# Start-up of the on-chip lookups: order of the constants, the queue that loads the hot ids, and how the first block of spread ids is moved out of PSUM

A Trainium2 kernel in raw Bass, reviewed for correctness before it was run.

## The reference

~~~python
import numpy as np
import jax
import jax.numpy as jnp
def _softmax(x, axis=-1):
    return jax.nn.softmax(x, axis=axis)
def _gelu(x):
    return jax.nn.gelu(x, approximate=True)
def _silu(x):
    return jax.nn.silu(x)
def _sigmoid(x):
    return jax.nn.sigmoid(x)
def _layernorm(x, axis=-1, eps=1e-05):
    m = jnp.mean(x, axis=axis, keepdims=True)
    v = jnp.var(x, axis=axis, keepdims=True)
    return (x - m) / jnp.sqrt(v + eps)
def _scatter_add(tgt, idx, src, axis=0):
    return tgt.at[idx].add(src)
def _segment_sum(src, seg, n):
    return jax.ops.segment_sum(src, seg, n)
kernel_name = 'mk_dlrm_tower_d1_rec_r8_35020c'
def setup_inputs(seed: int=0):
    np.random.seed(seed)
    _w = jnp.asarray
    def _rec_inputs():
        import jax
        import jax.numpy as jnp
        _tk = jax.random.key(seed)
        dense_ctx = jax.random.normal(jax.random.fold_in(_tk, 190), (512, 16), jnp.float32)
        ids = jnp.stack([jax.random.randint(jax.random.fold_in(_tk, 200 + f), (512,), 0, v, jnp.int32) for f, v in enumerate([12500, 125000, 1000, 12500, 12500, 125000, 1000, 1250, 125000, 1000, 1250, 125000, 12500, 125000, 12500, 1000, 1250, 125000, 1000, 12500, 1250, 12500, 1250, 1000, 1000, 1000, 12500, 1000, 12500, 12500, 1000, 1000, 12500, 1250, 1250, 12500, 12500, 1000, 12500])], axis=1)
        tbl_0 = 0.05 * jax.random.normal(jax.random.fold_in(_tk, 500 + 0), (12500, 32), jnp.float32)
        tbl_1 = 0.05 * jax.random.normal(jax.random.fold_in(_tk, 500 + 1), (125000, 32), jnp.float32)
        tbl_2 = 0.05 * jax.random.normal(jax.random.fold_in(_tk, 500 + 2), (1000, 32), jnp.float32)
        tbl_3 = 0.05 * jax.random.normal(jax.random.fold_in(_tk, 500 + 3), (12500, 32), jnp.float32)
        tbl_4 = 0.05 * jax.random.normal(jax.random.fold_in(_tk, 500 + 4), (12500, 32), jnp.float32)
        tbl_5 = 0.05 * jax.random.normal(jax.random.fold_in(_tk, 500 + 5), (125000, 32), jnp.float32)
        tbl_6 = 0.05 * jax.random.normal(jax.random.fold_in(_tk, 500 + 6), (1000, 32), jnp.float32)
        tbl_7 = 0.05 * jax.random.normal(jax.random.fold_in(_tk, 500 + 7), (1250, 32), jnp.float32)
        tbl_8 = 0.05 * jax.random.normal(jax.random.fold_in(_tk, 500 + 8), (125000, 32), jnp.float32)
        tbl_9 = 0.05 * jax.random.normal(jax.random.fold_in(_tk, 500 + 9), (1000, 32), jnp.float32)
        tbl_10 = 0.05 * jax.random.normal(jax.random.fold_in(_tk, 500 + 10), (1250, 32), jnp.float32)
        tbl_11 = 0.05 * jax.random.normal(jax.random.fold_in(_tk, 500 + 11), (125000, 32), jnp.float32)
        tbl_12 = 0.05 * jax.random.normal(jax.random.fold_in(_tk, 500 + 12), (12500, 32), jnp.float32)
        tbl_13 = 0.05 * jax.random.normal(jax.random.fold_in(_tk, 500 + 13), (125000, 32), jnp.float32)
        tbl_14 = 0.05 * jax.random.normal(jax.random.fold_in(_tk, 500 + 14), (12500, 32), jnp.float32)
        tbl_15 = 0.05 * jax.random.normal(jax.random.fold_in(_tk, 500 + 15), (1000, 32), jnp.float32)
        tbl_16 = 0.05 * jax.random.normal(jax.random.fold_in(_tk, 500 + 16), (1250, 32), jnp.float32)
        tbl_17 = 0.05 * jax.random.normal(jax.random.fold_in(_tk, 500 + 17), (125000, 32), jnp.float32)
        tbl_18 = 0.05 * jax.random.normal(jax.random.fold_in(_tk, 500 + 18), (1000, 32), jnp.float32)
        tbl_19 = 0.05 * jax.random.normal(jax.random.fold_in(_tk, 500 + 19), (12500, 32), jnp.float32)
        tbl_20 = 0.05 * jax.random.normal(jax.random.fold_in(_tk, 500 + 20), (1250, 32), jnp.float32)
        tbl_21 = 0.05 * jax.random.normal(jax.random.fold_in(_tk, 500 + 21), (12500, 32), jnp.float32)
        tbl_22 = 0.05 * jax.random.normal(jax.random.fold_in(_tk, 500 + 22), (1250, 32), jnp.float32)
        tbl_23 = 0.05 * jax.random.normal(jax.random.fold_in(_tk, 500 + 23), (1000, 32), jnp.float32)
        tbl_24 = 0.05 * jax.random.normal(jax.random.fold_in(_tk, 500 + 24), (1000, 32), jnp.float32)
        tbl_25 = 0.05 * jax.random.normal(jax.random.fold_in(_tk, 500 + 25), (1000, 32), jnp.float32)
        tbl_26 = 0.05 * jax.random.normal(jax.random.fold_in(_tk, 500 + 26), (12500, 32), jnp.float32)
        tbl_27 = 0.05 * jax.random.normal(jax.random.fold_in(_tk, 500 + 27), (1000, 32), jnp.float32)
        tbl_28 = 0.05 * jax.random.normal(jax.random.fold_in(_tk, 500 + 28), (12500, 32), jnp.float32)
        tbl_29 = 0.05 * jax.random.normal(jax.random.fold_in(_tk, 500 + 29), (12500, 32), jnp.float32)
        tbl_30 = 0.05 * jax.random.normal(jax.random.fold_in(_tk, 500 + 30), (1000, 32), jnp.float32)
        tbl_31 = 0.05 * jax.random.normal(jax.random.fold_in(_tk, 500 + 31), (1000, 32), jnp.float32)
        tbl_32 = 0.05 * jax.random.normal(jax.random.fold_in(_tk, 500 + 32), (12500, 32), jnp.float32)
        tbl_33 = 0.05 * jax.random.normal(jax.random.fold_in(_tk, 500 + 33), (1250, 32), jnp.float32)
        tbl_34 = 0.05 * jax.random.normal(jax.random.fold_in(_tk, 500 + 34), (1250, 32), jnp.float32)
        tbl_35 = 0.05 * jax.random.normal(jax.random.fold_in(_tk, 500 + 35), (12500, 32), jnp.float32)
        tbl_36 = 0.05 * jax.random.normal(jax.random.fold_in(_tk, 500 + 36), (12500, 32), jnp.float32)
        tbl_37 = 0.05 * jax.random.normal(jax.random.fold_in(_tk, 500 + 37), (1000, 32), jnp.float32)
        tbl_38 = 0.05 * jax.random.normal(jax.random.fold_in(_tk, 500 + 38), (12500, 32), jnp.float32)
        _rk = jax.random.fold_in(_tk, 7)
        W_top1 = 0.0363456 * jax.random.normal(jax.random.fold_in(_tk, 801), (757, 512), jnp.float32)
        W_top2 = 0.0441942 * jax.random.normal(jax.random.fold_in(_tk, 802), (512, 256), jnp.float32)
        W_top3 = 0.0625 * jax.random.normal(jax.random.fold_in(_tk, 803), (256, 1), jnp.float32)
        b_top1 = jnp.zeros((512,), jnp.float32)
        b_top2 = jnp.zeros((256,), jnp.float32)
        return (dense_ctx, ids, tbl_0, tbl_1, tbl_2, tbl_3, tbl_4, tbl_5, tbl_6, tbl_7, tbl_8, tbl_9, tbl_10, tbl_11, tbl_12, tbl_13, tbl_14, tbl_15, tbl_16, tbl_17, tbl_18, tbl_19, tbl_20, tbl_21, tbl_22, tbl_23, tbl_24, tbl_25, tbl_26, tbl_27, tbl_28, tbl_29, tbl_30, tbl_31, tbl_32, tbl_33, tbl_34, tbl_35, tbl_36, tbl_37, tbl_38, W_top1, b_top1, W_top2, b_top2, W_top3)
    dense_ctx, ids, tbl_0, tbl_1, tbl_2, tbl_3, tbl_4, tbl_5, tbl_6, tbl_7, tbl_8, tbl_9, tbl_10, tbl_11, tbl_12, tbl_13, tbl_14, tbl_15, tbl_16, tbl_17, tbl_18, tbl_19, tbl_20, tbl_21, tbl_22, tbl_23, tbl_24, tbl_25, tbl_26, tbl_27, tbl_28, tbl_29, tbl_30, tbl_31, tbl_32, tbl_33, tbl_34, tbl_35, tbl_36, tbl_37, tbl_38, W_top1, b_top1, W_top2, b_top2, W_top3 = _rec_inputs()
    def _L0_rec_setup():
        import jax, jax.numpy as jnp
        import numpy as np
        F = 39
        def _pair_indices(f):
            row, col = ([], [])
            for i in range(f - 1):
                for j in range(i + 1, f):
                    row.append(i)
                    col.append(j)
            return (np.array(row, np.int32), np.array(col, np.int32))
        ROW, COL = _pair_indices(F)
        key = jax.random.key(seed)
        k1, k2 = jax.random.split(key)
        B, k = (1024, 32)
        P = F * (F - 1) // 2
        inputs = jax.random.normal(k1, (B, F, k), dtype=jnp.float32)
        w = jax.random.normal(k2, (k, P, k), dtype=jnp.float32)
        return {'inputs': inputs, 'w': w}
    _L0_rec_all = _L0_rec_setup()
    _L0_rec_in = {k: v for k, v in _L0_rec_all.items() if k in ('w',)}
    del _L0_rec_all
    return {'dense_ctx': dense_ctx, 'ids': ids, 'tbl_0': tbl_0, 'tbl_1': tbl_1, 'tbl_2': tbl_2, 'tbl_3': tbl_3, 'tbl_4': tbl_4, 'tbl_5': tbl_5, 'tbl_6': tbl_6, 'tbl_7': tbl_7, 'tbl_8': tbl_8, 'tbl_9': tbl_9, 'tbl_10': tbl_10, 'tbl_11': tbl_11, 'tbl_12': tbl_12, 'tbl_13': tbl_13, 'tbl_14': tbl_14, 'tbl_15': tbl_15, 'tbl_16': tbl_16, 'tbl_17': tbl_17, 'tbl_18': tbl_18, 'tbl_19': tbl_19, 'tbl_20': tbl_20, 'tbl_21': tbl_21, 'tbl_22': tbl_22, 'tbl_23': tbl_23, 'tbl_24': tbl_24, 'tbl_25': tbl_25, 'tbl_26': tbl_26, 'tbl_27': tbl_27, 'tbl_28': tbl_28, 'tbl_29': tbl_29, 'tbl_30': tbl_30, 'tbl_31': tbl_31, 'tbl_32': tbl_32, 'tbl_33': tbl_33, 'tbl_34': tbl_34, 'tbl_35': tbl_35, 'tbl_36': tbl_36, 'tbl_37': tbl_37, 'tbl_38': tbl_38, 'W_top1': W_top1, 'b_top1': b_top1, 'W_top2': W_top2, 'b_top2': b_top2, 'W_top3': W_top3, 'L0_rec_w': _L0_rec_in['w']}
def reference(dense_ctx, ids, tbl_0, tbl_1, tbl_2, tbl_3, tbl_4, tbl_5, tbl_6, tbl_7, tbl_8, tbl_9, tbl_10, tbl_11, tbl_12, tbl_13, tbl_14, tbl_15, tbl_16, tbl_17, tbl_18, tbl_19, tbl_20, tbl_21, tbl_22, tbl_23, tbl_24, tbl_25, tbl_26, tbl_27, tbl_28, tbl_29, tbl_30, tbl_31, tbl_32, tbl_33, tbl_34, tbl_35, tbl_36, tbl_37, tbl_38, W_top1, b_top1, W_top2, b_top2, W_top3, L0_rec_w):
    import jax
    import jax.numpy as jnp
    def _L0_rec_ref(inputs, w):
        import jax, jax.numpy as jnp
        import numpy as np
        F = 39
        def _pair_indices(f):
            row, col = ([], [])
            for i in range(f - 1):
                for j in range(i + 1, f):
                    row.append(i)
                    col.append(j)
            return (np.array(row, np.int32), np.array(col, np.int32))
        ROW, COL = _pair_indices(F)
        p = inputs[:, ROW, :]
        q = inputs[:, COL, :]
        return jnp.einsum('bpc,apc,bpa->bp', p, w, q)
    e = jnp.stack([tbl_0[ids[:, 0]], tbl_1[ids[:, 1]], tbl_2[ids[:, 2]], tbl_3[ids[:, 3]], tbl_4[ids[:, 4]], tbl_5[ids[:, 5]], tbl_6[ids[:, 6]], tbl_7[ids[:, 7]], tbl_8[ids[:, 8]], tbl_9[ids[:, 9]], tbl_10[ids[:, 10]], tbl_11[ids[:, 11]], tbl_12[ids[:, 12]], tbl_13[ids[:, 13]], tbl_14[ids[:, 14]], tbl_15[ids[:, 15]], tbl_16[ids[:, 16]], tbl_17[ids[:, 17]], tbl_18[ids[:, 18]], tbl_19[ids[:, 19]], tbl_20[ids[:, 20]], tbl_21[ids[:, 21]], tbl_22[ids[:, 22]], tbl_23[ids[:, 23]], tbl_24[ids[:, 24]], tbl_25[ids[:, 25]], tbl_26[ids[:, 26]], tbl_27[ids[:, 27]], tbl_28[ids[:, 28]], tbl_29[ids[:, 29]], tbl_30[ids[:, 30]], tbl_31[ids[:, 31]], tbl_32[ids[:, 32]], tbl_33[ids[:, 33]], tbl_34[ids[:, 34]], tbl_35[ids[:, 35]], tbl_36[ids[:, 36]], tbl_37[ids[:, 37]], tbl_38[ids[:, 38]]], axis=1)
    z = _L0_rec_ref(e, L0_rec_w)
    z = z.reshape(z.shape[0], -1)
    h = jnp.concatenate([z, dense_ctx], axis=1)
    h = jnp.maximum(h @ W_top1 + b_top1, 0.0)
    h = jnp.maximum(h @ W_top2 + b_top2, 0.0)
    y = h @ W_top3
    return y
_drawn_inputs = setup_inputs
def setup_inputs(seed=0):
    import zlib
    import numpy as np
    out = dict(_drawn_inputs(seed))
    spreads = {'b_top1': (0.0, 0.1), 'b_top2': (0.0, 0.1)}
    factors = {}
    for name, (base, spread) in spreads.items():
        noise = np.random.default_rng([zlib.crc32(name.encode()), seed]).standard_normal(out[name].shape)
        drawn = base * np.exp(spread * noise) if base else spread * noise
        out[name] = jnp.asarray(drawn.astype(out[name].dtype))
    for name, factor in factors.items():
        out[name] = (out[name] * factor).astype(out[name].dtype)
    return out
~~~

## The kernel before

This version passed the check below.

~~~python
from contextlib import ExitStack
import numpy as np
import concourse.bass as bass
from concourse import mybir
ALU = mybir.AluOpType
ACT = mybir.ActivationFunctionType
BF16 = mybir.dt.bfloat16
F16 = mybir.dt.float16
F32 = mybir.dt.float32
I32 = mybir.dt.int32
U16 = mybir.dt.uint16
U8 = mybir.dt.uint8
P = 128
F = 39
K = 32
B = 512
NCHUNK = B // P
G = P // K
NBLK = -(-F // G)
NDENSE = 16
H1, H2 = 512, 256
M1, M2 = H1 // P, H2 // P
HALVES = [slice(0, B // 2), slice(B // 2, B)]
TABLE_ROWS = [12500, 125000, 1000, 12500, 12500, 125000, 1000, 1250, 125000, 1000, 1250, 125000, 12500,
              125000, 12500, 1000, 1250, 125000, 1000, 12500, 1250, 12500, 1250, 1000, 1000, 1000, 12500,
              1000, 12500, 12500, 1000, 1000, 12500, 1250, 1250, 12500, 12500, 1000, 12500]
HP = 125
LOOKED = [0, 1, 2, 4]
GATHERED = [J for J in range(NBLK) if J not in LOOKED]
NHOT = len(LOOKED)
SMALL = [f for f in range(F) if TABLE_ROWS[f] == 1000] + [f for f in range(F) if TABLE_ROWS[f] == 1250]
HOT_FIELDS = [SMALL[G * h:G * h + G] for h in range(NHOT)]
NSLICE = [TABLE_ROWS[fields[0]] // HP for fields in HOT_FIELDS]
assert all(TABLE_ROWS[f] == HP * n for fields, n in zip(HOT_FIELDS, NSLICE) for f in fields)
SLICE_BASE = [sum(NSLICE[:h]) for h in range(NHOT)]
ROW_SETS = sorted(set(NSLICE))
HOT_BUFS = 6
_rest = [f for f in range(F) if not any(f in fields for fields in HOT_FIELDS)]
BLOCKS = []
for _J in range(NBLK):
    if _J in LOOKED:
        BLOCKS.append(HOT_FIELDS[LOOKED.index(_J)])
    else:
        BLOCKS.append(_rest[:G])
        _rest = _rest[G:]
assert not _rest
FIELDS_IN = [len(fields) for fields in BLOCKS]
DIAGONAL = [[(0, 1), (0, 2), (1, 3)], [(2, 1), (3, 0), (3, 2)]]
LAST_DIAGONAL = [(2, 0), (0, 1), (1, 2)]
QUADS = []
for _J in range(NBLK):
    QUADS += [(_J, _I, FIELDS_IN[_J]) for _I in range(_J)]
    QUADS.append((_J, _J, 2 if FIELDS_IN[_J] == G else 1))
NQUAD = len(QUADS)
TILE_BASE = [sum(n for _, _, n in QUADS[:q]) for q in range(NQUAD + 1)]
NTILE = TILE_BASE[-1]
FIRST_QUAD = [min(q for q in range(NQUAD) if QUADS[q][0] == J) for J in range(NBLK)]
LAST_QUAD = [max(q for q in range(NQUAD) if QUADS[q][0] == J) for J in range(NBLK)]
W_BASE = [sum(J + 1 for J in range(_J)) for _J in range(NBLK + 1)]
WTILES = W_BASE[NBLK]
TBANKS = 6
XTILES = 12
RUNS, RUN_BANK, RUN_SLOT = [], [], []
for _q in range(NQUAD):
    _n = 2 if FIELDS_IN[QUADS[_q][0]] == G else 3
    for _i in range(0, QUADS[_q][2], _n):
        _k = sum(FIELDS_IN[QUADS[_run[0]][0]] == FIELDS_IN[QUADS[_q][0]] for _run in RUNS)
        RUNS.append((_q, _i, min(_n, QUADS[_q][2] - _i)))
        RUN_BANK.append(_n * (_k % (TBANKS // _n)))
        RUN_SLOT.append(_n * (_k % (XTILES // _n)))
NRUN = len(RUNS)
RUN_OF_TILE = [p for p, (_, _, n) in enumerate(RUNS) for _ in range(n)]
FIRST_TILE = [TILE_BASE[q] + i for q, i, _ in RUNS]
def run_ahead(p, at):
    return max([i + 1 for i in range(p) if at[i] < at[p] + RUNS[p][2] and at[p] < at[i] + RUNS[i][2]], default=0)
ZTILES = P // G
ZM = ZTILES // G
NZ = -(-NTILE // ZTILES)
ROUNDS = [[0, 1], [2, 3], [4]]
SEL_LAG = 2
KEEP_LEAD = {J: 1 if J in (6, 7, 8) else 3 for J in GATHERED}
PACE = 1
Z_LAG = 2
PAUSE = 256
WARM = [2, 2]
def sources(q):
    J, I, n = QUADS[q]
    if I < J:
        return [[(r, c) for c in range(G)] for r in range(n)]
    if FIELDS_IN[J] == G:
        return DIAGONAL
    return [LAST_DIAGONAL]
def source_rows(q, i):
    J, I, n = QUADS[q]
    if I < J:
        return slice(K * i, K * i + K)
    return slice(P // n * i, P // n * i + P // n)
def w_tile(q):
    J, I, _ = QUADS[q]
    return W_BASE[J] + I
def pair_of(a, b):
    i, j = min(a, b), max(a, b)
    return i * (2 * F - i - 1) // 2 + (j - i - 1)
def z_row(t, r):
    return (t // ZTILES) * P + (t % G) * K + (t % ZTILES // G) * G + r
_taken = {(TILE_BASE[q] + i, c) for q in range(NQUAD) for i, tile in enumerate(sources(q)) for _, c in tile}
_free = [z_row(t, c) for t in range(NTILE) for c in range(G) if (t, c) not in _taken]
DENSE_ROWS = []
while len(DENSE_ROWS) < NDENSE // 2:
    _a, _b = _free[:2]
    if _a // P == _b // P:
        DENSE_ROWS.append((min(_a, _b), abs(_a - _b)))
    _free = _free[2 if _a // P == _b // P else 1:]
DENSE_BLOCKS = sorted({first // P for first, _ in DENSE_ROWS})
def plan():
    steps, done = [], 0
    early = [(m, n) for n in range(len(ROUNDS)) for m in range(M1)]
    since = 0
    def sums(upto, exact):
        nonlocal done
        end = TILE_BASE[upto + 1] if upto >= 0 else 0
        while done < end and (exact or end - done >= G - done % G):
            n = min(G - done % G, end - done)
            steps.append(("sums", done, n))
            done += n
            if done % ZTILES == 0 or done == NTILE:
                steps.append(("z", (done - 1) // ZTILES, sum(s[0] == "sums" for s in steps)))
    def there(zb):
        names = [s[:2] for s in steps]
        return ("z", zb) in names and sum(s[0] == "quad" for s in names[names.index(("z", zb)):]) > Z_LAG
    steps += [("ids", 0), ("lower", 0), ("ids", 1), ("hot", 0, 0, 8), ("look", 0, 0, 3), ("lower", 1), ("ids", 2),
              ("look", 0, 3, 8), ("keep", 0), ("lower", 2), ("ids", 3), ("hot", 1, 0, 8), ("look", 1, 0, 8),
              ("lower", 3), ("keep", 1), ("hot", 2, 0, 8), ("look", 2, 0, 8), ("keep", 2), ("hot", 3, 0, 4),
              ("quad", 0), ("look", 3, 0, 2), ("hot", 3, 4, 6), ("quad", 1), ("look", 3, 2, 4), ("hot", 3, 6, 8),
              ("quad", 2), ("look", 3, 4, 6), ("hot", 3, 8, 10), ("quad", 3), ("look", 3, 6, 10), ("keep", 4),
              ("keep", 3)]
    sums(1, True)
    for q in range(4, NQUAD):
        J = QUADS[q][0]
        steps.append(("quad", q))
        since += 1
        for T in GATHERED[1:]:
            if q == FIRST_QUAD[T] - KEEP_LEAD[T]:
                steps.append(("keep", T))
        if early and since >= PACE and all(there(zb) for zb in ROUNDS[early[0][1]]):
            steps.append(("early", *early.pop(0)))
            since = 0
        sums(q - SEL_LAG, False)
        sums(q - SEL_LAG - 1, True)
    sums(NQUAD - 2, True)
    steps += [("early", *e) for e in early]
    sums(NQUAD - 1, True)
    return steps
PLAN = plan()
TURNS = [s[1] for s in PLAN if s[0] == "keep"]
SUMS = [s for s in PLAN if s[0] == "sums"]
EARLY = [s[1:] for s in PLAN if s[0] == "early"]
SUMS_THROUGH = [next(i + 1 for i, s in enumerate(SUMS) if s[1] + s[2] >= FIRST_TILE[p] + RUNS[p][2])
                for p in range(NRUN)]
assert sorted(TURNS) == list(range(NBLK))
assert [T for T in TURNS if T in LOOKED] == LOOKED and [T for T in TURNS if T in GATHERED] == GATHERED
def turns(J):
    return TURNS.index(J) + 1
def lay_out_weights(w, W_top1):
    wst = np.zeros((G, K, WTILES, G, K), w.dtype)
    w1 = np.zeros((NZ * P, H1), W_top1.dtype)
    for q, (J, I, n) in enumerate(QUADS):
        for i, tile in enumerate(sources(q)):
            for src, c in tile:
                a, b = BLOCKS[J][src], BLOCKS[I][c]
                block = w[:, pair_of(a, b), :]
                wst[src, :, w_tile(q), c, :] = block if a > b else block.T
                w1[z_row(TILE_BASE[q] + i, c)] = W_top1[pair_of(a, b)]
    for i, (first, step) in enumerate(DENSE_ROWS):
        w1[first:first + step + 1:step] = W_top1[F * (F - 1) // 2 + 2 * i:][:2]
    return wst.reshape(P, WTILES * P), w1
def dlrm_tower(nc, tables, hot_tables, ids, hot_ids, dense_t, wst, w1, w2, columns, y):
    with ExitStack() as ctx:
        def sb(name, shape, dt=F32):
            return ctx.enter_context(nc.sbuf_tensor(name, shape, dt))
        def sem(name):
            return ctx.enter_context(nc.semaphore(name))
        ids_sb = sb("ids_sb", [P, NCHUNK * F], I32)
        ident = sb("ident", [P, P])
        sel = sb("sel", [P, ZM, K])
        gathered = {J: sb(f"gathered{J}", [P, NCHUNK, P]) for J in GATHERED}
        eT = sb("eT", [P, NBLK, B])
        w_sb = sb("w_sb", [P, WTILES, P])
        prod = sb("prod", [P, XTILES, B])
        row_int = {n: sb(f"row_int{n}", [P, n], I32) for n in ROW_SETS}
        row_of = {n: sb(f"row_of{n}", [P, n]) for n in ROW_SETS}
        hot_ids_sb = sb("hot_ids_sb", [NHOT * G, B], I32)
        ids16 = sb("ids16", [NHOT * G, B], F16)
        spread = sb("spread", [NHOT * G, NHOT * G, HP], F16)
        ids_half = [sb(f"ids_half{h}", [P, G, B], F16) for h in range(NHOT)]
        tabs = sb("tabs", [P, G * K * sum(NSLICE)])
        tab = [tabs[:, G * K * SLICE_BASE[h]:G * K * (SLICE_BASE[h] + NSLICE[h])].rearrange("p (f c) -> p f c", f=G)
               for h in range(NHOT)]
        upper = [tab[h].bitcast(BF16) for h in range(NHOT)]
        bytes_of = [tab[h].bitcast(U8) for h in range(NHOT)]
        lower = [[sb(f"lower{i}_{h}", [P, G, NSLICE[h] * K], BF16) for h in range(NHOT)] for i in range(2)]
        hot = [sb(f"hot{i}", [P, G, B], BF16) for i in range(HOT_BUFS)]
        columns_sb = sb("columns_sb", [P, M1 + 2 * M2])
        b1_sb = columns_sb[:, 0:M1]
        b2_sb = columns_sb[:, M1:M1 + M2]
        w3_sb = columns_sb[:, M1 + M2:]
        w1_sb = sb("w1_sb", [P, NZ, H1])
        w2_sb = sb("w2_sb", [P, M1, H2])
        z_sb = sb("z_sb", [P, NZ, B])
        pause = sb("pause", [P, PAUSE])
        h_early = [tabs[:, M1 * B * i:M1 * B * (i + 1)].rearrange("p (m b) -> p m b", m=M1) for i in range(2)]
        h1_sum = [prod[:, m, :] for m in range(M1)]
        h1_sb = [prod[:, M1 + m, :] for m in range(M1)]
        h2_sb = [prod[:, 2 * M1 + m, :] for m in range(M2)]
        y_sb = prod[:, 2 * M1 + M2, 0:P]
        ps = ctx.enter_context(nc.psum_tensor("ps", [P, 8, B], F32))
        z_ps, side_ps = ps[:, 6, :], ps[:, 7, :]
        look_ps = [[ps[:, bank, :] for bank in banks] for banks in [(0, 1), (2, 3), (0, 1), (6, 7)]]
        ids_ps = [ps[0:HP, bank:bank + G, :] for bank in (0, 4, 4, 4)]
        h1_ps = [[ps[:, bank, of] for bank in banks] for of, banks in zip(HALVES, [(1, 5, 2, 3), (0, 4, 7, 6)])]
        h2_ps = [[ps[:, bank, of] for bank in banks] for of, banks in zip(HALVES, [(1, 5), (2, 3)])]
        y_ps = [ps[2 * K * i:2 * K * i + K + 1, bank, 0:P] for i, bank in enumerate((0, 4))]
        y_rows = [y_sb[2 * K * i:2 * K * i + K + 1, :] for i in range(len(HALVES))]
        ids_in = sem("ids_in")
        hot_ids_in = sem("hot_ids_in")
        tab_in = [sem(f"tab_in{h}") for h in range(NHOT)]
        w_in = [sem(f"w_in{J}") for J in range(NBLK)]
        mlp_in = sem("mlp_in")
        consts_zero = sem("consts_zero")
        consts_made = sem("consts_made")
        pad_zeroed = sem("pad_zeroed")
        warm_zeroed = sem("warm_zeroed")
        rows_numbered = sem("rows_numbered")
        rows_made = sem("rows_made")
        ids16_made = sem("ids16_made")
        spread_made = sem("spread_made")
        ids_spread = sem("ids_spread")
        ids_half_made = sem("ids_half_made")
        lower_made = sem("lower_made")
        hot_made = sem("hot_made")
        hot_used = sem("hot_used")
        rows_in = {J: sem(f"rows_in{J}") for J in GATHERED}
        paused = sem("paused")
        turned = sem("turned")
        eT_made = sem("eT_made")
        t_made = sem("t_made")
        multiplied = sem("multiplied")
        summed = sem("summed")
        z_kept = sem("z_kept")
        dense_in = {zb: sem(f"dense_in{zb}") for zb in DENSE_BLOCKS}
        early_made = sem("early_made")
        early_kept = sem("early_kept")
        early_added = sem("early_added")
        h1_made = sem("h1_made")
        h1_added = sem("h1_added")
        h1_kept = sem("h1_kept")
        h2_made = sem("h2_made")
        h2_kept = sem("h2_kept")
        y_made = sem("y_made")
        y_kept = sem("y_kept")
        y_out = sem("y_out")
        mlp_loads = [(w1_sb[:, :, :], w1.rearrange("(k p) n -> p k n", p=P)),
                     (w2_sb[:, :, :], w2.rearrange("(k p) n -> p k n", p=P)),
                     (columns_sb[:, :], columns)]
        tab_pieces = [(0, 112), (112, HP)]
        hot_block = [(h, c) for h in range(NHOT) for c in range(NSLICE[h])]
        def wait_z(engine, zb):
            engine.wait_ge(z_kept, zb + 1)
            if zb in DENSE_BLOCKS:
                engine.wait_ge(dense_in[zb], 16 * sum(first // P == zb for first, _ in DENSE_ROWS))
        block = ctx.enter_context(nc.Block())
        @block.sync
        def _(sp):
            def load_table(h):
                for a, b in tab_pieces:
                    sp.dma_start(tab[h][a:b, :, :].rearrange("p f c -> p (f c)"),
                                 hot_tables[h][a:b, :]).then_inc(tab_in[h], 16)
            def load_w(J):
                a, b = W_BASE[J], W_BASE[J + 1]
                sp.dma_start(w_sb[:, a:b, :].rearrange("p t c -> p (t c)"),
                             wst[:, P * a:P * b]).then_inc(w_in[J], 16)
            sp.dma_start(ids_sb[:, :], ids).then_inc(ids_in, 16)
            sp.dma_start(hot_ids_sb[:, :], hot_ids).then_inc(hot_ids_in, 16)
            load_table(0)
            load_table(1)
            load_table(2)
            for J in range(3):
                load_w(J)
            load_table(3)
            for J in range(3, NBLK):
                load_w(J)
            for dst, src in mlp_loads:
                sp.dma_start(dst, src).then_inc(mlp_in, 16)
            for step in PLAN:
                if step[0] == "z" and step[1] in DENSE_BLOCKS:
                    sp.wait_ge(z_kept, step[1] + 1)
                    for i, (first, row_step) in enumerate(DENSE_ROWS):
                        if first // P == step[1]:
                            p = first % P
                            sp.dma_start(z_sb[p:p + row_step + 1:row_step, step[1], :],
                                         dense_t[2 * i:2 * i + 2, :]).then_inc(dense_in[step[1]], 16)
            sp.wait_ge(y_kept, len(HALVES))
            sp.dma_start(y.rearrange("(g b) o -> g (b o)", b=P), y_sb[0:P:K, :]).then_inc(y_out, 16)
            sp.wait_ge(y_out, 16)
        @block.gpsimd
        def _(pool):
            pool.memset(ident[:, :], 0.0).then_inc(consts_zero, 1)
            pool.memset(sel[:, :, :], 1.0).then_inc(consts_zero, 1)
            for n in ROW_SETS:
                pool.iota(row_int[n][:, :], pattern=[[1, n]], base=0, channel_multiplier=n).then_inc(rows_numbered, 1)
            pool.wait_ge(consts_zero, 2)
            pool.affine_select(out=ident[:, :], in_=ident[:, :], compare_op=ALU.not_equal, fill=1.0, base=0,
                               pattern=[[-1, P]], channel_multiplier=1).then_inc(consts_made, 1)
            pool.affine_select(out=sel[:, :, :], in_=sel[:, :, :], compare_op=ALU.is_ge, fill=0.0, base=0,
                               pattern=[[P, ZM], [-K, K]], channel_multiplier=1).then_inc(consts_made, 1)
            pool.wait_ge(consts_made, 2)
            pool.affine_select(out=sel[:, :, :], in_=sel[:, :, :], compare_op=ALU.is_ge, fill=0.0, base=K - 1,
                               pattern=[[-P, ZM], [K, K]], channel_multiplier=-1).then_inc(consts_made, 1)
            pool.wait_ge(ids_in, 16)
            fields = [(J, r) for J in GATHERED for r in range(FIELDS_IN[J])]
            pauses = 0
            for J, r in fields:
                f = BLOCKS[J][r]
                for b in range(NCHUNK):
                    pool.indirect_dma_start(
                        gathered[J][:, b, K * r:K * r + K], None, tables[f],
                        bass.IndirectOffsetOnAxis(ap=ids_sb[:, F * b + f:F * b + f + 1], axis=0),
                    ).then_inc(rows_in[J], 16)
                    if pauses:
                        pool.wait_ge(paused, pauses)
                    if (J, r, b) != (*fields[-1], NCHUNK - 1):
                        pool.memset(pause[:, :], 0.0).then_inc(paused, 1)
                        pauses += 1
            for i, (m, n) in enumerate(EARLY):
                if n > 0:
                    pool.wait_ge(early_kept, i + 1)
                    if n > 1:
                        pool.wait_ge(early_added, i - 2 * M1 + 1)
                    pool.tensor_tensor(h_early[0][:, m, :], h_early[0][:, m, :], h_early[1][:, m, :],
                                       ALU.add).then_inc(early_added, 1)
        @block.scalar
        def _(act):
            act.wait_ge(hot_ids_in, 16)
            act.activation(ids16[:, :], hot_ids_sb[:, :], ACT.Copy).then_inc(ids16_made, 1)
            act.wait_ge(rows_numbered, len(ROW_SETS))
            for n in ROW_SETS:
                act.activation(row_of[n][:, :], row_int[n][:, :], ACT.Copy).then_inc(rows_made, 1)
            for step in PLAN:
                if step[0] == "ids":
                    h = step[1]
                    act.wait_ge(ids_spread, h + 1)
                    act.activation(ids_half[h][0:HP, :, :], ids_ps[h], ACT.Copy).then_inc(ids_half_made, 1)
                elif step[0] == "lower":
                    h = step[1]
                    act.wait_ge(tab_in[h], 16 * len(tab_pieces))
                    for i in range(2):
                        act.activation(lower[i][h][0:HP, :, :], bytes_of[h][0:HP, :, 1 - i::4], ACT.Copy,
                                       scale=256.0 if i == 0 else 1.0).then_inc(lower_made, 1)
                elif step[0] == "keep":
                    J = step[1]
                    n = K * FIELDS_IN[J]
                    if J in LOOKED:
                        h = LOOKED.index(J)
                        act.wait_ge(hot_used, SLICE_BASE[h] + NSLICE[h])
                        words = eT[:, J, :]
                        act.activation(words.bitcast(BF16)[:, 1::2], look_ps[h][0], ACT.Copy)
                        act.activation(words.bitcast(U16)[:, 0::2], look_ps[h][1], ACT.Copy).then_inc(eT_made, 1)
                    else:
                        act.wait_ge(turned, GATHERED.index(J) + 1)
                        act.activation(eT[0:n, J, :], side_ps[0:n, :], ACT.Copy).then_inc(eT_made, 1)
                elif step[0] == "z":
                    act.wait_ge(summed, step[2])
                    if step[1] < NZ - 1:
                        act.activation(z_sb[:, step[1], :], z_ps, ACT.Copy).then_inc(z_kept, 1)
                    else:
                        for of in HALVES:
                            act.activation(z_sb[:, step[1], of], z_ps[:, of], ACT.Copy).then_inc(z_kept, 1)
                elif step[0] == "early":
                    m, n = step[1:]
                    i = EARLY.index((m, n))
                    act.wait_ge(early_made, i + 1)
                    if n == 0:
                        act.wait_ge(mlp_in, 16 * len(mlp_loads))
                        act.wait_ge(lower_made, 2 * NHOT)
                        act.wait_ge(hot_used, len(hot_block))
                        act.activation(h_early[0][:, m, :], side_ps, ACT.Identity,
                                       bias=b1_sb[:, m:m + 1]).then_inc(early_kept, 1)
                    else:
                        if n > 1:
                            act.wait_ge(early_added, i - 2 * M1 + 1)
                        act.activation(h_early[1][:, m, :], side_ps, ACT.Copy).then_inc(early_kept, 1)
            for i, of in enumerate(HALVES):
                for m in range(M1):
                    act.wait_ge(h1_added, M1 * i + m + 1)
                    act.activation(h1_sb[m][:, of], h1_sum[m][:, of], ACT.Relu).then_inc(h1_kept, 1)
            for i, of in enumerate(HALVES):
                for m in range(M2):
                    act.wait_ge(h2_made, M2 * i + m + 1)
                    act.activation(h2_sb[m][:, of], h2_ps[i][m], ACT.Relu, bias=b2_sb[:, m:m + 1]).then_inc(h2_kept, 1)
            for i, of in enumerate(HALVES):
                act.wait_ge(y_made, i + 1)
                act.activation(y_rows[i], y_ps[i], ACT.Copy).then_inc(y_kept, 1)
        @block.vector
        def _(dve):
            dve.memset(prod[0:K, 0, :], 0.0).then_inc(warm_zeroed, 1)
            n = K * FIELDS_IN[NBLK - 1]
            dve.memset(eT[n:P, NBLK - 1, :], 0.0).then_inc(pad_zeroed, 1)
            dve.wait_ge(consts_made, 3)
            dve.tensor_copy(spread[:, :, :], ident[0:NHOT * G, 0:NHOT * G].rearrange("p (f o) -> p f o", o=1)
                            .broadcast_to([NHOT * G, NHOT * G, HP])).then_inc(spread_made, 1)
            for step in PLAN:
                if step[0] == "hot":
                    h, c0, c1 = step[1:]
                    if c0 == 0:
                        dve.wait_ge(rows_made, len(ROW_SETS))
                        dve.wait_ge(ids_half_made, h + 1)
                    for c in range(c0, c1):
                        n = SLICE_BASE[h] + c
                        if n >= HOT_BUFS:
                            dve.wait_ge(hot_used, n - HOT_BUFS + 1)
                        dve.tensor_scalar(hot[n % HOT_BUFS][0:HP, :, :], ids_half[h][0:HP, :, :],
                                          row_of[NSLICE[h]][0:HP, c:c + 1], None, ALU.is_equal).then_inc(hot_made, 1)
                elif step[0] == "quad":
                    q = step[1]
                    J, I, _ = QUADS[q]
                    for p in range(NRUN):
                        if RUNS[p][0] != q:
                            continue
                        n = RUNS[p][2]
                        dve.wait_ge(t_made, p + 1)
                        if q == FIRST_QUAD[J]:
                            dve.wait_ge(eT_made, turns(J))
                        if run_ahead(p, RUN_SLOT):
                            dve.wait_ge(summed, SUMS_THROUGH[run_ahead(p, RUN_SLOT) - 1])
                        s, x = RUN_BANK[p], RUN_SLOT[p]
                        dve.tensor_tensor(prod[:, x:x + n, :], ps[:, s:s + n, :],
                                          eT[:, I:I + 1, :].broadcast_to([P, n, B]), ALU.mult).then_inc(multiplied, 1)
            for i, of in enumerate(HALVES):
                for m in range(M1):
                    dve.wait_ge(h1_made, M1 * i + m + 1)
                    if i == 0 and m == 0:
                        dve.wait_ge(early_kept, len(EARLY))
                        dve.wait_ge(early_added, M1 * (len(ROUNDS) - 1))
                        dve.wait_ge(summed, len(SUMS))
                    dve.tensor_tensor(h1_sum[m][:, of], h1_ps[i][m], h_early[0][:, m, of],
                                      ALU.add).then_inc(h1_added, 1)
        @block.tensor
        def _(pe):
            side_used = [(eT_made, turns(LOOKED[-1]))]
            def side_free():
                while side_used:
                    pe.wait_ge(*side_used.pop())
            def keep_warm(bank, n):
                zeros = prod[0:K, 0, :]
                for _ in range(n):
                    pe.matmul(ps[:, bank, 0:B // 2], zeros[:, 0:P], zeros[:, 0:B // 2], start=True, stop=True)
            pe.wait_ge(warm_zeroed, 1)
            keep_warm(2, WARM[0])
            pe.wait_ge(consts_made, 3)
            pe.wait_ge(ids16_made, 1)
            pe.wait_ge(spread_made, 1)
            for step in PLAN:
                if step[0] == "ids":
                    h = step[1]
                    if h > 1:
                        pe.wait_ge(ids_half_made, h)
                    for r in range(G):
                        mm = pe.matmul(ids_ps[h][:, r, :], spread[:, G * h + r, :], ids16[:, :], start=True, stop=True)
                    mm.then_inc(ids_spread, 1)
                    if h == 1:
                        pe.wait_ge(ids_half_made, 1)
                        keep_warm(2, WARM[1])
                elif step[0] == "look":
                    h, c0, c1 = step[1:]
                    if c0 == 0:
                        pe.wait_ge(tab_in[h], 16 * len(tab_pieces))
                        pe.wait_ge(lower_made, 2 * (h + 1))
                        if h == 2:
                            pe.wait_ge(eT_made, turns(LOOKED[0]))
                    for c in range(c0, c1):
                        n = SLICE_BASE[h] + c
                        pe.wait_ge(hot_made, n + 1)
                        first, last = c == 0, c == NSLICE[h] - 1
                        for r in range(G):
                            pe.matmul(look_ps[h][0][K * r:K * r + K, :],
                                      upper[h][0:HP, r, 2 * K * c + 1:2 * K * c + 2 * K:2],
                                      hot[n % HOT_BUFS][0:HP, r, :], start=first, stop=last)
                        for i in range(2):
                            for r in range(G):
                                mm = pe.matmul(look_ps[h][1][K * r:K * r + K, :],
                                               lower[i][h][0:HP, r, K * c:K * c + K],
                                               hot[n % HOT_BUFS][0:HP, r, :],
                                               start=(first and i == 0), stop=(last and i == 1))
                        mm.then_inc(hot_used, 1)
                elif step[0] == "keep" and step[1] in GATHERED:
                    J = step[1]
                    n = K * FIELDS_IN[J]
                    pe.wait_ge(rows_in[J], 16 * FIELDS_IN[J] * NCHUNK)
                    side_free()
                    for b in range(NCHUNK):
                        mm = pe.transpose(side_ps[0:n, P * b:P * b + P], gathered[J][:, b, 0:n], ident[:, :])
                    mm.then_inc(turned, 1)
                    side_used.append((eT_made, turns(J)))
                elif step[0] == "quad":
                    q = step[1]
                    J, I, nt = QUADS[q]
                    if q == FIRST_QUAD[J]:
                        pe.wait_ge(eT_made, turns(J))
                        pe.wait_ge(w_in[J], 16)
                        if J == NBLK - 1:
                            pe.wait_ge(pad_zeroed, 1)
                    if q == 0:
                        pe.wait_ge(ids_half_made, NHOT)
                        pe.wait_ge(eT_made, turns(2))
                    for p in range(NRUN):
                        if RUNS[p][0] != q:
                            continue
                        _, first, n = RUNS[p]
                        if run_ahead(p, RUN_BANK):
                            pe.wait_ge(multiplied, run_ahead(p, RUN_BANK))
                        for i in range(first, first + n):
                            rows = source_rows(q, i)
                            mm = pe.matmul(ps[:, RUN_BANK[p] + i - first, :], w_sb[rows, w_tile(q), :],
                                           eT[rows, J, :], start=True, stop=True)
                        mm.then_inc(t_made, 1)
                elif step[0] == "sums":
                    for t in range(step[1], step[1] + step[2]):
                        p = RUN_OF_TILE[t]
                        u = t % ZTILES
                        if t == step[1] or p != RUN_OF_TILE[t - 1]:
                            pe.wait_ge(multiplied, p + 1)
                        if t == 0:
                            pe.wait_ge(eT_made, turns(4))
                        elif u == 0:
                            pe.wait_ge(z_kept, t // ZTILES)
                        mm = pe.matmul(z_ps[K * (u % G):K * (u % G) + K, :], sel[:, u // G, :],
                                       prod[:, RUN_SLOT[p] + t - FIRST_TILE[p], :],
                                       start=(u < G), stop=(u >= ZTILES - G or t >= NTILE - G))
                    mm.then_inc(summed, 1)
                elif step[0] == "early":
                    m, n = step[1:]
                    side_free()
                    if n == 0:
                        pe.wait_ge(mlp_in, 16 * len(mlp_loads))
                    for zb in ROUNDS[n]:
                        wait_z(pe, zb)
                        mm = pe.matmul(side_ps, w1_sb[:, zb, P * m:P * m + P], z_sb[:, zb, :],
                                       start=(zb == ROUNDS[n][0]), stop=(zb == ROUNDS[n][-1]))
                    mm.then_inc(early_made, 1)
                    side_used.append((early_kept, EARLY.index((m, n)) + 1))
            for i, of in enumerate(HALVES):
                for m in range(M1):
                    if m == 0:
                        pe.wait_ge(z_kept, NZ + i)
                    if i == 0 and m == 0:
                        wait_z(pe, NZ - 1)
                        pe.wait_ge(multiplied, NRUN)
                        side_free()
                    pe.matmul(h1_ps[i][m], w1_sb[:, NZ - 1, P * m:P * m + P], z_sb[:, NZ - 1, of],
                              start=True, stop=True).then_inc(h1_made, 1)
            for i, of in enumerate(HALVES):
                for k in range(M1):
                    pe.wait_ge(h1_kept, M1 * i + k + 1)
                    if k == 0:
                        pe.wait_ge(h1_added, M1 * (i + 1))
                    for m in range(M2):
                        mm = pe.matmul(h2_ps[i][m], w2_sb[:, k, P * m:P * m + P], h1_sb[k][:, of],
                                       start=(k == 0), stop=(k == M1 - 1))
                        if k == M1 - 1:
                            mm.then_inc(h2_made, 1)
            for i, of in enumerate(HALVES):
                for k in range(M2):
                    pe.wait_ge(h2_kept, M2 * i + k + 1)
                    for c in range(2):
                        g = 2 * i + c
                        mm = pe.matmul(ps[K * g:K * g + 1, 4 * i, 0:P], w3_sb[:, k:k + 1],
                                       h2_sb[k][:, P * g:P * g + P], start=(k == 0), stop=(k == M2 - 1))
                mm.then_inc(y_made, 1)
def kernel(**inputs):
    import concourse.bacc as bacc
    from concourse.bass_utils import run_bass_kernel_spmd
    a = {k: np.asarray(v) for k, v in inputs.items()}
    wst, w1 = lay_out_weights(a["L0_rec_w"], a["W_top1"])
    gathered_fields = [f for J in GATHERED for f in BLOCKS[J]]
    arrays = {f"tbl_{f}": np.ascontiguousarray(a[f"tbl_{f}"]) for f in gathered_fields}
    for h, fields in enumerate(HOT_FIELDS):
        arrays[f"hot_{h}"] = np.concatenate([a[f"tbl_{f}"].reshape(HP, -1) for f in fields], axis=1)
    arrays["ids"] = np.ascontiguousarray(a["ids"].reshape(NCHUNK, P, F).transpose(1, 0, 2).reshape(P, -1))
    arrays["hot_ids"] = np.ascontiguousarray(a["ids"].T[[f for fields in HOT_FIELDS for f in fields]])
    arrays["dense_t"] = np.ascontiguousarray(a["dense_ctx"].T)
    arrays["wst"], arrays["w1"] = wst, w1
    arrays["w2"] = np.ascontiguousarray(a["W_top2"])
    arrays["columns"] = np.concatenate(
        [a[n].reshape(-1, P).T for n in ("b_top1", "b_top2", "W_top3")], axis=1)
    nc = bacc.Bacc("TRN2", target_bir_lowering=False, num_devices=1)
    ap = {name: nc.dram_tensor(name, v.shape, mybir.dt.from_np(v.dtype), kind="ExternalInput").ap()
          for name, v in arrays.items()}
    y = nc.dram_tensor("y", (B, 1), F32, kind="ExternalOutput").ap()
    dlrm_tower(nc, {f: ap[f"tbl_{f}"] for f in gathered_fields}, [ap[f"hot_{h}"] for h in range(NHOT)],
               *(ap[n] for n in ("ids", "hot_ids", "dense_t", "wst", "w1", "w2", "columns")), y)
    r = run_bass_kernel_spmd(nc, [arrays], core_ids=[0])
    return r.results[0]["y"]
~~~

## The change

The change shortens the path from launch to the first one-hot compare. The hot ids are loaded from the ScalarE queue instead of waiting behind the SP loads. The identity is finished before `sel`, so VectorE can build `spread` after one constant, and TensorE waits for `sel` only at its first sum. The first block of spread ids is signalled per matmul and evacuated by two engines: ScalarE takes fields 0, 1 and 3, VectorE takes field 2. `halves_of` restates the counts of `ids_half_made` for the two extra increments.

~~~diff
--- before.py
+++ after.py
@@ -160,8 +160,10 @@
 assert sorted(TURNS) == list(range(NBLK))
 assert [T for T in TURNS if T in LOOKED] == LOOKED and [T for T in TURNS if T in GATHERED] == GATHERED
 def turns(J):
     return TURNS.index(J) + 1
+def halves_of(h):
+    return h + 3
 def lay_out_weights(w, W_top1):
     wst = np.zeros((G, K, WTILES, G, K), w.dtype)
     w1 = np.zeros((NZ * P, H1), W_top1.dtype)
     for q, (J, I, n) in enumerate(QUADS):
@@ -279,9 +281,8 @@
                 a, b = W_BASE[J], W_BASE[J + 1]
                 sp.dma_start(w_sb[:, a:b, :].rearrange("p t c -> p (t c)"),
                              wst[:, P * a:P * b]).then_inc(w_in[J], 16)
             sp.dma_start(ids_sb[:, :], ids).then_inc(ids_in, 16)
-            sp.dma_start(hot_ids_sb[:, :], hot_ids).then_inc(hot_ids_in, 16)
             load_table(0)
             load_table(1)
             load_table(2)
             for J in range(3):
@@ -304,14 +305,15 @@
             sp.wait_ge(y_out, 16)
         @block.gpsimd
         def _(pool):
             pool.memset(ident[:, :], 0.0).then_inc(consts_zero, 1)
-            pool.memset(sel[:, :, :], 1.0).then_inc(consts_zero, 1)
+            pool.wait_ge(consts_zero, 1)
+            pool.affine_select(out=ident[:, :], in_=ident[:, :], compare_op=ALU.not_equal, fill=1.0, base=0,
+                               pattern=[[-1, P]], channel_multiplier=1).then_inc(consts_made, 1)
             for n in ROW_SETS:
                 pool.iota(row_int[n][:, :], pattern=[[1, n]], base=0, channel_multiplier=n).then_inc(rows_numbered, 1)
+            pool.memset(sel[:, :, :], 1.0).then_inc(consts_zero, 1)
             pool.wait_ge(consts_zero, 2)
-            pool.affine_select(out=ident[:, :], in_=ident[:, :], compare_op=ALU.not_equal, fill=1.0, base=0,
-                               pattern=[[-1, P]], channel_multiplier=1).then_inc(consts_made, 1)
             pool.affine_select(out=sel[:, :, :], in_=sel[:, :, :], compare_op=ALU.is_ge, fill=0.0, base=0,
                                pattern=[[P, ZM], [-K, K]], channel_multiplier=1).then_inc(consts_made, 1)
             pool.wait_ge(consts_made, 2)
             pool.affine_select(out=sel[:, :, :], in_=sel[:, :, :], compare_op=ALU.is_ge, fill=0.0, base=K - 1,
@@ -339,18 +341,25 @@
                     pool.tensor_tensor(h_early[0][:, m, :], h_early[0][:, m, :], h_early[1][:, m, :],
                                        ALU.add).then_inc(early_added, 1)
         @block.scalar
         def _(act):
+            act.dma_start(hot_ids_sb[:, :], hot_ids).then_inc(hot_ids_in, 16)
             act.wait_ge(hot_ids_in, 16)
             act.activation(ids16[:, :], hot_ids_sb[:, :], ACT.Copy).then_inc(ids16_made, 1)
             act.wait_ge(rows_numbered, len(ROW_SETS))
             for n in ROW_SETS:
                 act.activation(row_of[n][:, :], row_int[n][:, :], ACT.Copy).then_inc(rows_made, 1)
             for step in PLAN:
                 if step[0] == "ids":
                     h = step[1]
-                    act.wait_ge(ids_spread, h + 1)
-                    act.activation(ids_half[h][0:HP, :, :], ids_ps[h], ACT.Copy).then_inc(ids_half_made, 1)
+                    if h == 0:
+                        for part in (slice(0, 2), slice(3, 4)):
+                            act.wait_ge(ids_spread, part.stop)
+                            act.activation(ids_half[h][0:HP, part, :], ids_ps[h][:, part, :],
+                                           ACT.Copy).then_inc(ids_half_made, 1)
+                    else:
+                        act.wait_ge(ids_spread, G * (h + 1))
+                        act.activation(ids_half[h][0:HP, :, :], ids_ps[h], ACT.Copy).then_inc(ids_half_made, 1)
                 elif step[0] == "lower":
                     h = step[1]
                     act.wait_ge(tab_in[h], 16 * len(tab_pieces))
                     for i in range(2):
@@ -402,19 +411,21 @@
                 act.activation(y_rows[i], y_ps[i], ACT.Copy).then_inc(y_kept, 1)
         @block.vector
         def _(dve):
             dve.memset(prod[0:K, 0, :], 0.0).then_inc(warm_zeroed, 1)
+            dve.wait_ge(consts_made, 1)
+            dve.tensor_copy(spread[:, :, :], ident[0:NHOT * G, 0:NHOT * G].rearrange("p (f o) -> p f o", o=1)
+                            .broadcast_to([NHOT * G, NHOT * G, HP])).then_inc(spread_made, 1)
             n = K * FIELDS_IN[NBLK - 1]
             dve.memset(eT[n:P, NBLK - 1, :], 0.0).then_inc(pad_zeroed, 1)
-            dve.wait_ge(consts_made, 3)
-            dve.tensor_copy(spread[:, :, :], ident[0:NHOT * G, 0:NHOT * G].rearrange("p (f o) -> p f o", o=1)
-                            .broadcast_to([NHOT * G, NHOT * G, HP])).then_inc(spread_made, 1)
+            dve.wait_ge(ids_spread, 3)
+            dve.tensor_copy(ids_half[0][0:HP, 2, :], ids_ps[0][:, 2, :]).then_inc(ids_half_made, 1)
             for step in PLAN:
                 if step[0] == "hot":
                     h, c0, c1 = step[1:]
                     if c0 == 0:
                         dve.wait_ge(rows_made, len(ROW_SETS))
-                        dve.wait_ge(ids_half_made, h + 1)
+                        dve.wait_ge(ids_half_made, halves_of(h))
                     for c in range(c0, c1):
                         n = SLICE_BASE[h] + c
                         if n >= HOT_BUFS:
                             dve.wait_ge(hot_used, n - HOT_BUFS + 1)
@@ -455,21 +466,20 @@
                 for _ in range(n):
                     pe.matmul(ps[:, bank, 0:B // 2], zeros[:, 0:P], zeros[:, 0:B // 2], start=True, stop=True)
             pe.wait_ge(warm_zeroed, 1)
             keep_warm(2, WARM[0])
-            pe.wait_ge(consts_made, 3)
             pe.wait_ge(ids16_made, 1)
             pe.wait_ge(spread_made, 1)
             for step in PLAN:
                 if step[0] == "ids":
                     h = step[1]
                     if h > 1:
-                        pe.wait_ge(ids_half_made, h)
+                        pe.wait_ge(ids_half_made, halves_of(h - 1))
                     for r in range(G):
-                        mm = pe.matmul(ids_ps[h][:, r, :], spread[:, G * h + r, :], ids16[:, :], start=True, stop=True)
-                    mm.then_inc(ids_spread, 1)
+                        pe.matmul(ids_ps[h][:, r, :], spread[:, G * h + r, :], ids16[:, :],
+                                  start=True, stop=True).then_inc(ids_spread, 1)
                     if h == 1:
-                        pe.wait_ge(ids_half_made, 1)
+                        pe.wait_ge(ids_half_made, halves_of(0))
                         keep_warm(2, WARM[1])
                 elif step[0] == "look":
                     h, c0, c1 = step[1:]
                     if c0 == 0:
@@ -509,9 +519,9 @@
                         pe.wait_ge(w_in[J], 16)
                         if J == NBLK - 1:
                             pe.wait_ge(pad_zeroed, 1)
                     if q == 0:
-                        pe.wait_ge(ids_half_made, NHOT)
+                        pe.wait_ge(ids_half_made, halves_of(NHOT - 1))
                         pe.wait_ge(eT_made, turns(2))
                     for p in range(NRUN):
                         if RUNS[p][0] != q:
                             continue
@@ -529,8 +539,9 @@
                         u = t % ZTILES
                         if t == step[1] or p != RUN_OF_TILE[t - 1]:
                             pe.wait_ge(multiplied, p + 1)
                         if t == 0:
+                            pe.wait_ge(consts_made, 3)
                             pe.wait_ge(eT_made, turns(4))
                         elif u == 0:
                             pe.wait_ge(z_kept, t // ZTILES)
                         mm = pe.matmul(z_ps[K * (u % G):K * (u % G) + K, :], sel[:, u // G, :],
~~~

## The check

The check is the build for the chip, then a run in the instruction-level simulator with its race detector on. The run must end, and the outputs must be finite and agree with the reference within bounds. The ways it can end:

A. it passes
B. a data race: two accesses to the same memory (SBUF, PSUM or DRAM) that nothing orders, a PSUM bank conflict among them
C. a semaphore race: a wait that different increments can meet, or an increment or clear that is not ordered with a wait and can change what the wait sees
D. deadlock or hang: instructions wait on each other for ever, whether the build finds the cycle, the simulator stops, or the run times out
E. NaN or inf turns up in an output or on the way
F. wrong values: finite, but they differ from the reference by more than the check allows
G. a read of memory that was never written or still holds another tile's data, or an access out of bounds
H. the build refuses the kernel: no space, an operand or instruction that the hardware rules do not allow, or a check of the builder such as low-precision accumulation
I. the chip stops the program with an error

## The review, before the run

**`ids_half_made`, the riskiest place.** Before the change only ScalarE raised this semaphore, so its n-th increment had one meaning. Now there are two producers. ScalarE adds one for `slice(0, 2)` and one for `slice(3, 4)` of block 0, then one each for blocks 1, 2 and 3. VectorE adds one for `ids_half[0][0:HP, 2, :]`. The total is 6, and `halves_of(h) = h + 3` gives 3, 4, 5, 6, so the arithmetic is right if VectorE's increment is among the first three.

Nothing forces that:
- ScalarE's block 1 copy waits only on `act.wait_ge(ids_spread, G * (h + 1))`, which is 8, and on `tab_in[0]` through `lower` 0.
- TensorE reaches `ids_spread` 8 without waiting for any evacuation. The guard is `if h > 1`, and the `halves_of(0)` wait comes after the block 1 matmuls.
- So ScalarE can issue its two block 0 increments and its block 1 increment while VectorE has not finished field 2. The value is then 3 without VectorE.

Two waits for 3 can therefore be met by different sets of increments:
- TensorE's `pe.wait_ge(ids_half_made, halves_of(0))` guards `keep_warm(2, WARM[1])`, which writes PSUM bank 2. `ids_ps[0][:, 2, :]` is bank 2, the bank VectorE reads.
- VectorE's own wait before `hot` 0 should cover its write of field 2 before `tensor_scalar` reads it. The Trainium skill's page "VectorE: DVE Perf Modes" says that order on one engine alone does not make a read after write safe.

In likely timing VectorE wins. Its copy is 512 columns, while ScalarE must do two copies, wait for a table DMA and run two `lower` activations first. That is timing, not an order. A detector that reasons about which increments can meet a wait should object; a run's values would probably be right.

**Later waits on the same semaphore.** Value 4 is exact. Block 2 needs `ids_spread` 12, and TensorE issues those matmuls only after waiting for 4. Values 5 and 6 are likewise complete sets.

**`ids_spread`.** There are 16 increments, one per matmul, all from TensorE. Waits are 2 and 4 (ScalarE), 3 (VectorE), then 8, 12 and 16. All are consistent.

**Banks in block 0.** ScalarE reads banks 0-1 after 2 matmuls and bank 3 after 4; VectorE reads bank 2 after 3. TensorE meanwhile writes later banks, then 4-7, and bank 2 again in `keep_warm(2, WARM[1])`. `look` 0 on banks 0-1 follows `hot_made`. `look` 1 on banks 2-3 follows VectorE work issued after the copy. Safe, apart from `keep_warm(2, WARM[1])` on bank 2.

**Constants.** GpSimd finishes `ident` as `consts_made` 1, and VectorE waits for 1 before `spread`. TensorE's transposes get `ident` through `spread_made`. `sel` needs 3, and `pe.wait_ge(consts_made, 3)` now stands at t == 0, before its first use. `consts_zero` 1 can only be the `ident` memset, since the `sel` memset is issued after that wait.

**Hot ids DMA.** ScalarE issues it and waits for 16 before the cast. It is the sole user of `hot_ids_in`. Safe.

**Deadlock.** VectorE's new wait for `ids_spread` 3 needs `warm_zeroed`, `ids16_made` and `spread_made`. VectorE's two come earlier in its program and ScalarE's has no dependence on VectorE. No cycle.

**Shapes and numerics.** `part` slices match on both sides, and field 2 is `[125, 512]` fp32 to fp16, exact for these ids. Fields 0-1, 2 and 3 cover the block, so no byte is left unwritten.

Least trust: the shared `ids_half_made` at value 3.

A 19%, B 11%, C 65%, D 1%, E 0.5%, F 1%, G 1%, H 1%, I 0.5%

Forecast: C.

## The result

The version failed with a semaphore race.

~~~text
SemaphoreRace: Activation (I-598) increments semaphore 126:ids_half_made from 3 to 4 and is not ordered after DVE (I-727)'s wait for it >= 3, which can be met by DVE (I-724) (incremented it to 2) and also by this update: on hardware the wait may pass after either.
~~~

## The repair

A later version passed the same check. Against the failing version:

~~~diff
--- before.py
+++ after.py
@@ -162,7 +162,7 @@
 def turns(J):
     return TURNS.index(J) + 1
 def halves_of(h):
-    return h + 3
+    return h + 2
 def lay_out_weights(w, W_top1):
     wst = np.zeros((G, K, WTILES, G, K), w.dtype)
     w1 = np.zeros((NZ * P, H1), W_top1.dtype)
@@ -238,6 +238,7 @@
         spread_made = sem("spread_made")
         ids_spread = sem("ids_spread")
         ids_half_made = sem("ids_half_made")
+        third_made = sem("third_made")
         lower_made = sem("lower_made")
         hot_made = sem("hot_made")
         hot_used = sem("hot_used")
@@ -418,13 +419,14 @@
             n = K * FIELDS_IN[NBLK - 1]
             dve.memset(eT[n:P, NBLK - 1, :], 0.0).then_inc(pad_zeroed, 1)
             dve.wait_ge(ids_spread, 3)
-            dve.tensor_copy(ids_half[0][0:HP, 2, :], ids_ps[0][:, 2, :]).then_inc(ids_half_made, 1)
+            dve.tensor_copy(ids_half[0][0:HP, 2, :], ids_ps[0][:, 2, :]).then_inc(third_made, 1)
             for step in PLAN:
                 if step[0] == "hot":
                     h, c0, c1 = step[1:]
                     if c0 == 0:
                         dve.wait_ge(rows_made, len(ROW_SETS))
                         dve.wait_ge(ids_half_made, halves_of(h))
+                        dve.wait_ge(third_made, 1)
                     for c in range(c0, c1):
                         n = SLICE_BASE[h] + c
                         if n >= HOT_BUFS:
@@ -478,6 +480,7 @@
                         pe.matmul(ids_ps[h][:, r, :], spread[:, G * h + r, :], ids16[:, :],
                                   start=True, stop=True).then_inc(ids_spread, 1)
                     if h == 1:
+                        pe.wait_ge(third_made, 1)
                         pe.wait_ge(ids_half_made, halves_of(0))
                         keep_warm(2, WARM[1])
                 elif step[0] == "look":
~~~

## Which parts matter

Each of these was run through the same check:

- only the part of the repair at lines 165 to 165 (from `return h + 3`) of the failing version: failed with a semaphore race ("SemaphoreRace: DVE (I-727) waits for semaphore $126 ids_half_made >= 2, which can be met by Activation (I-591) (incremented it to 1), DVE (I-724) (incremented it to 2) and also by Activation (I-591) (incremented it to 1), Activation (I-593) (incremented it to 3): on hardware the wait may pass after either.")
- only the part of the repair at lines 241 to 241 (from `lower_made = sem("lower_made")`) of the failing version: failed with a semaphore race, as before
- the repair without its part at lines 165 to 165 (from `return h + 3`) of the failing version: deadlocked ("DeadlockException: Deadlock detected! / simulate(): machine quiescent with 56 timeline(s) still parked — deadlock: /   core 0 I-1164: parked on DeviceAcquire { device: Engine { engine: PE, component: WAIT_STAGE }, role: OTHER, parts: DeviceParts { mask: 65535, mode: 0 } }")
- the repair without its part at lines 421 to 421 (from `dve.tensor_copy(ids_half[0][0:HP, 2, :], ids_ps[0][:, 2, :]).then_inc(`) of the failing version: failed with a semaphore race ("SemaphoreRace: DVE (I-727) waits for semaphore $126 ids_half_made >= 2, which can be met by Activation (I-591) (incremented it to 1), DVE (I-724) (incremented it to 2) and also by Activation (I-591) (incremented it to 1), Activation (I-593) (incremented it to 3): on hardware the wait may pass after either.")
- the repair without its part at lines 428 to 428 (from `for c in range(c0, c1):`) of the failing version: failed with a data race ("RaceCondition: Single-core race (core 0) / READ(ids_half0) without proper synchronization with prior op WRITE(ids_half0) which is DVE instruction #4, but this READ is only synchronized with DVE instructions through #2. / Prior Instruction I-724 : DVE TensorCopy wait:S[ids_spread]>=3 out=[dt.float16@ids_half0_set+1024:[[2048, 125], [1, 512]]] in=[dt.float32@ps_set+1024:[[4096, 125], [1, 512]]]  update:S[third_made]++1")
- the repair without its part at lines 481 to 481 (from `pe.wait_ge(ids_half_made, halves_of(0))`) of the failing version: failed with a data race ("PsumBankConflict: PSUM bank conflict (core 0): PE WRITE(ps) and the earlier DVE READ(ps) both use PSUM bank 2, partitions 0-31, and nothing orders them: the earlier instruction is DVE instruction #4 and engine PE is only synchronized with DVE instructions through #2. Two engines may not access one 2048-byte PSUM bank within the same 32-partition quadrant at the same time, reads included and whether or not their bytes overlap (here partitions 0-124 on DVE and 0-127 on PE): the bank is one single-ported RAM per partition and the hardware does not arbitrate")

## Why

**The fault.** Two engines raise `ids_half_made`, and VectorE's increment is not ordered against ScalarE's first three. ScalarE raises it twice for block 0 (`for part in (slice(0, 2), slice(3, 4)):`) and then once for each later block. VectorE raises it once, through `dve.tensor_copy(ids_half[0][0:HP, 2, :], ids_ps[0][:, 2, :]).then_inc(ids_half_made, 1)`. With `return h + 3`, the waits for block 0 ask for 3 and take that to mean ScalarE's two copies plus VectorE's one.

Nothing makes VectorE's increment one of the first three. ScalarE's copy of block 1 waits for `ids_spread` to reach `G * (h + 1)`, which is 8, and `lower` 0 before it waits for the table. TensorE issues all eight matmuls without waiting for any evacuation, because its guard is `if h > 1` and its `halves_of(0)` wait stands after the block 1 matmuls. So block 1's copy may count as the third increment in VectorE's place.

**The message.** The message has the value go to 2 by I-724 and from 3 to 4 by I-598. The part runs, which print the same ids, add 1 by I-591 and 3 by I-593, and these two fit ScalarE's two block 0 copies. By the code I-598 is then ScalarE's next increment, block 1's copy. I-724 is shown to be VectorE's copy of field 2. Leave I-724 out, and I-591, I-593 and I-598 still make 3. I-727, VectorE's wait before `hot` 0, may therefore pass on either set. That the simulated order was harmless does not matter to the check.

**What the repair does.** VectorE's increment moves to its own semaphore, `third_made`. `ids_half_made` then has one producer that works in program order, and each of its values again has one meaning. This is a cure, because the missing order is supplied and not merely hidden. The part runs show what each line does:

- The moved increment at line 421 is necessary. Without it, 2 can be met by I-591 with I-724 or by I-591 with I-593, and the same kind of race is reported. Changing only the count at line 165 fails in the same way.
- The count `return h + 2` is necessary, since only five increments remain. With `h + 3`, TensorE's wait before block 2's matmuls asks for 4. Only block 2's copy on ScalarE could make it 4, and that copy waits for `ids_spread` 12, which those later matmuls raise. The run without this line deadlocked with PE parked. The tool does not name the semaphore, so the cycle is read from the code.
- VectorE's wait on `third_made` orders its write of field 2 before its own `tensor_scalar` reads. Without it the tool reports a data race on `ids_half0` against I-724.
- TensorE's wait on `third_made` orders VectorE's read of bank 2 before `keep_warm(2, WARM[1])`. Without it the tool reports a PSUM bank conflict on bank 2.
- The declaration alone changes nothing.

The other edits of the change are untouched by the repair, which passed: the earlier `ident`, the later wait for `sel`, the ScalarE DMA and the `ids_spread` increment per matmul.

**Not settled.** TensorE's wait for 3 has the same two possible sets by the code, but the message names only VectorE's wait. Whether TensorE's would have been reported next was not run.

## On a chip

It could go wrong, but by the code only if block 1's copy on ScalarE finishes before VectorE's copy of field 2, which no run shows. VectorE could then read stale ids, since the Trainium skill's page "VectorE: DVE Perf Modes" says program order does not make a same-engine read after write safe, or `keep_warm` could collide with VectorE's read of bank 2, which the page "PSUM — Partial Sum Buffer" says the hardware does not arbitrate. By the code ScalarE has two `lower` activations between its block 0 copies and that increment, so harm looks unlikely in ordinary timing.

## The review in hindsight

The forecast was right, and so was the cause. The step that decided it was asking whether three increments could arrive without VectorE: "TensorE reaches `ids_spread` 8 without waiting for any evacuation. The guard is `if h > 1`". From that the review found that block 1's copy can take VectorE's place, which is what the message says of I-598.

It also did not stop at the total, where "`halves_of(h) = h + 3` gives 3, 4, 5, 6" looked correct, and it set aside likely timing as no order. The two accesses it said the waits should protect, VectorE's read of field 2 and the write to bank 2 by `keep_warm`, are the two that the part runs reported once their `third_made` waits were removed. It named TensorE's wait as ambiguous too; the tool named only VectorE's, so that half is unconfirmed. No real flaw shows in the decisive argument.

## What to carry to other kernels

When a change adds a second engine as producer of a counted semaphore, a correct total is not enough. For each wait, list every increment that could have happened by then, and see whether the value can be reached with one of the intended ones missing because the other engine ran ahead. If it can, one cure is to give the second producer its own semaphore and lower the old counts to match. Then check each consumer of the second producer's work, and each later writer of the memory it reads, for a wait on that semaphore. That includes the producing engine itself when it reads back what it wrote.
